# Two transformer layers: local attention, NF4 FFN, cross-attention, routed experts

A Trainium2 kernel in Tile, and a series of changes to it. Each change is traced through the code, then its result is given.

The kernel keeps sixteen [128, 512] blocks `xs` in SBUF and updates them in place through local attention, a feed-forward network with dequantised NF4 weights, cross-attention with int8-style rounding, and a mixture of 32 experts with six picks per token. TensorE does the matmuls and transposes into three two-slot PSUM pools, VectorE and ScalarE evacuate and normalise, and GpSimd does masks, `pow` and the indirect DMAs. The generators `attn`, `nf4`, `ffn`, `cross`, `moe_in` and `router` are advanced by `interleave`, so the code order of their steps is fixed when the kernel is built. Tokens are scattered by `slots` into the DRAM tile `xb`, each expert's rows are computed into `yb`, and the last loop gathers and weights them by `gates`. The framework derives all semaphores from tile accesses, and SBUF pools open and close as a stack, each sized by its tags times their slots.

## The inputs

The reference program's inputs, by name, type and shape:

~~~text
x: float32 [16, 128, 512]
ctx_2048: float32 [16, 128, 512]
L0_xattn_w_in: float32 [384, 128]
L0_xattn_b_in: float32 [384]
L0_xattn_w_out: float32 [128, 128]
L0_xattn_b_out: float32 [128]
L0_xattn_w_ct: float32 [128, 128]
L0_xattn_b_ct: float32 [128]
L0_ffn_weight1: bfloat16 [1408, 512]
L0_ffn_weight2: bfloat16 [1408, 512]
L0_ffn_weight3: bfloat16 [512, 1408]
L1_xattn_wq: float32 [512, 512]
L1_xattn_bq: float32 [512]
L1_xattn_wkv: float32 [1024, 512]
L1_xattn_bkv: float32 [1024]
L1_xattn_wp: float32 [512, 512]
L1_xattn_bp: float32 [512]
L1_ffn_gate_w: float32 [32, 512]
L1_ffn_bias: float32 [32]
L1_ffn_w_gate: float32 [32, 256, 512]
L1_ffn_w_up: float32 [32, 256, 512]
L1_ffn_w_down: float32 [32, 512, 256]
L1_ffn_sg: float32 [256, 512]
L1_ffn_su: float32 [256, 512]
L1_ffn_sd: float32 [512, 256]
~~~

## The kernel

This version passes the check below.

~~~python
from contextlib import ExitStack
import numpy as np
import concourse.bacc as bacc
import concourse.bass as bass
import concourse.tile as tile
from concourse import mybir
from concourse._compat import with_exitstack
from concourse.bass_utils import run_bass_kernel_spmd
from concourse.masks import make_identity
F32 = mybir.dt.float32
BF16 = mybir.dt.bfloat16
I32 = mybir.dt.int32
AF = mybir.ActivationFunctionType
ALU = mybir.AluOpType
AX = mybir.AxisListType
PSUM = bass.MemoryType.PSUM
DRAM = bass.MemoryType.DRAM
P = 128
NB = 16
D = 512
FF = 1408
NFC = FF // P
NE = 32
TOPK = 6
CAP = 192
INTER = 256
NU = NB // 2
NEG = -3.0e38
MAGIC = 12582912.0
FAR = 1048576.0
NF4_ABOVE = (
    -0.84765625, -0.609375, -0.458984375, -0.33984375, -0.2353515625, -0.138671875, -0.045654296875,
    0.039794921875, 0.1201171875, 0.203125, 0.291015625, 0.388671875, 0.5, 0.640625, 0.859375,
)
NF4_STEP = (
    0.3046875, 0.171875, 0.12890625, 0.109375, 0.1005859375, 0.09326171875, 0.09130859375,
    0.07958984375, 0.08154296875, 0.0849609375, 0.091796875, 0.103515625, 0.12109375, 0.16015625,
    0.27734375,
)
def interleave(*gens):
    live = [[g, w, 0.0] for g, w in gens]
    while live:
        entry = min(live, key=lambda e: e[2])
        entry[2] += entry[1]
        if next(entry[0], StopIteration) is StopIteration:
            live.remove(entry)
def chain(*gens):
    for g in gens:
        yield from g
@with_exitstack
def kernel_body(ctx: ExitStack, tc: tile.TileContext, t: dict, out: bass.AP):
    nc = tc.nc
    V, S, G, T = nc.vector, nc.scalar, nc.gpsimd, nc.tensor
    const = ctx.enter_context(tc.tile_pool(name="const", bufs=1))
    xpool = ctx.enter_context(tc.tile_pool(name="xpool", bufs=1))
    dram = ctx.enter_context(tc.tile_pool(name="dram", bufs=1, space=DRAM))
    ps_s = ctx.enter_context(tc.tile_pool(name="ps_s", bufs=2, space=PSUM))
    ps_t = ctx.enter_context(tc.tile_pool(name="ps_t", bufs=2, space=PSUM))
    ps_m = ctx.enter_context(tc.tile_pool(name="ps_m", bufs=2, space=PSUM))
    stat = ctx.enter_context(tc.tile_pool(name="stat", bufs=6))
    def wide():
        return ps_s.tile([P, 2, 512], F32, tag="wide", name="wide")
    def turned(dtype=F32):
        return ps_t.tile([P, 4, P], dtype, tag="turned", name="turned")
    def summed():
        return ps_m.tile([P, 512], F32, tag="summed", name="summed")
    ident = const.tile([P, P], F32, name="ident")
    make_identity(nc, ident)
    ident16 = const.tile([P, P], BF16, name="ident16")
    V.tensor_copy(ident16, ident)
    ones = const.tile([P, P], F32, name="ones")
    G.memset(ones, 1.0)
    before = const.tile([P, P], F32, name="before")
    G.memset(before, 1.0)
    G.affine_select(
        out=before, in_=before, compare_op=ALU.is_gt, fill=0.0, base=0, pattern=[[1, P]], channel_multiplier=-1
    )
    band = const.tile([P, 256], F32, name="band")
    G.memset(band, 0.0)
    G.affine_select(
        out=band, in_=band, compare_op=ALU.is_ge, fill=NEG, base=0, pattern=[[1, 256]], channel_multiplier=-1
    )
    G.affine_select(
        out=band, in_=band, compare_op=ALU.is_ge, fill=NEG, base=P, pattern=[[-1, 256]], channel_multiplier=1
    )
    minus_half = const.tile([P, 1], F32, name="minus_half")
    G.memset(minus_half, -0.5)
    xs = []
    for n in range(NB):
        xt = xpool.tile([P, D], F32, name=f"x{n}")
        nc.sync.dma_start(out=xt, in_=t["x"][n])
        xs.append(xt)
    def load(pool, name, shape, dtype=F32, view=None, queue=None):
        w = pool.tile(shape, dtype, name=f"{name}_sb")
        (queue or nc.scalar).dma_start(out=w, in_=view if view is not None else t[name])
        return w
    def layernorm(dst, src):
        st = stat.tile([P, 6], F32, name="bn_st")
        V.bn_stats(st, src)
        mv = stat.tile([P, 2], F32, name="bn_mv")
        V.bn_aggr(mv, st)
        ve = stat.tile([P, 1], F32, name="bn_ve")
        G.tensor_scalar(ve, mv[:, 1:2], 1e-5, None, ALU.add)
        rstd = stat.tile([P, 1], F32, name="bn_rstd")
        G.tensor_tensor(rstd, ve, minus_half, ALU.pow)
        V.tensor_scalar(dst, src, mv[:, 0:1], rstd, ALU.subtract, ALU.mult)
    def turn4(dst, src, copy):
        tp = turned()
        for c in range(4):
            T.transpose(tp[:, c, :], src[:, c * P : (c + 1) * P], ident)
        copy(dst, tp)
    def qdq(dst, src):
        am = stat.tile([P, 1], F32, name="q_am")
        V.tensor_reduce(am, src, AX.X, ALU.max, apply_absolute_value=True)
        s = stat.tile([P, 1], F32, name="q_s")
        V.tensor_scalar(s, am, 1.0 / 127.0, 1e-8, ALU.mult, ALU.max)
        rs = stat.tile([P, 1], F32, name="q_rs")
        V.reciprocal(rs, s)
        V.tensor_scalar(dst, src, rs, MAGIC, ALU.mult, ALU.add)
        V.tensor_scalar(dst, dst, -MAGIC, 127.0, ALU.add, ALU.min)
        V.tensor_scalar(dst, dst, -127.0, s, ALU.max, ALU.mult)
    def expert_weights(w):
        gate = w[:, : 2 * D].rearrange("p (c i) -> p c i", c=4)
        up = w[:, 2 * D : 4 * D].rearrange("p (c i) -> p c i", c=4)
        down = w[:, 4 * D :].rearrange("p (c i) -> p c i", c=2)
        return gate, up, down
    def silu_mul(dst, a, b, pool, name):
        th = pool.tile(list(a.shape), F32, name=name)
        S.activation(th, a, AF.Tanh, scale=0.5)
        V.scalar_tensor_tensor(th, th, 1.0, a, ALU.add, ALU.mult)
        V.scalar_tensor_tensor(dst, th, 0.5, b, ALU.mult, ALU.mult)
    def glu(dst, wg, wu, x, N, pool):
        ps = wide()
        for m, w in enumerate((wg, wu)):
            for i in range(2):
                for c in range(4):
                    T.matmul(
                        ps[:, m, i * N : (i + 1) * N], lhsT=w[:, c, i * P : (i + 1) * P], rhs=x[:, c, :],
                        start=(c == 0), stop=(c == 3),
                    )
        a, b = (ps[:, m, : 2 * N].rearrange("p (i n) -> p i n", i=2) for m in range(2))
        silu_mul(dst, a, b, pool, "glu_th")
    ab = ctx.enter_context(ExitStack())
    wab = ab.enter_context(tc.tile_pool(name="wab", bufs=1))
    act = ab.enter_context(tc.tile_pool(name="act", bufs=2))
    wqk = load(wab, "wqk", [P, 4, P])
    bqk = load(wab, "bqk", [P, 4])
    wv0 = load(wab, "wv0", [P, P])
    bv0 = load(wab, "bv0", [P, P])
    wo0 = load(wab, "wo0", [P, P])
    bo0 = load(wab, "bo0", [P, 1])
    wct = load(wab, "wct", [P, P])
    bct = load(wab, "bct", [P, 1])
    w1t = wab.tile([P, 4, FF], F32, name="w1t")
    w2t = wab.tile([P, 4, FF], F32, name="w2t")
    w3t = wab.tile([P, NFC, D], F32, name="w3t")
    def attn(n):
        xt = xs[n]
        enc = act.tile([P, D], F32, name="enc")
        nc.sync.dma_start(out=enc, in_=t["ctx"][n])
        xn = act.tile([P, D], F32, name="xn")
        layernorm(xn, xt)
        qk = act.tile([P, 4, D], F32, name="qk")
        for m in range(4):
            pq = summed()
            T.matmul(pq, lhsT=wqk[:, m, :], rhs=xn, start=True, stop=True)
            if m % 2 == 0:
                S.activation(qk[:, m, :], pq, AF.Identity, bias=bqk[:, m : m + 1])
            else:
                V.tensor_scalar(qk[:, m, :], pq, bqk[:, m : m + 1], None, ALU.add)
        va = act.tile([P, 5, 8, 17], F32, name="va")
        G.memset(va[:, :, :, 16:17], 1.0)
        pv = wide()
        for b in range(5):
            lo, hi = max(0, 128 * b - 64), min(D, 128 * b + 64)
            T.matmul(
                pv[: hi - lo, b // 4, (b % 4) * P : (b % 4 + 1) * P],
                lhsT=xn[:, lo:hi], rhs=wv0, start=True, stop=True,
            )
        heads = bv0.rearrange("p (h i) -> p h i", i=16)
        V.tensor_tensor(
            va[:64, 0, :, :16], pv[:64, 0, :P].rearrange("p (h i) -> p h i", i=16), heads[:64], ALU.add
        )
        V.tensor_tensor(
            va[:, 1:4, :, :16], pv[:, 0, P:].rearrange("p (b h i) -> p b h i", b=3, i=16),
            heads.unsqueeze(1).to_broadcast([P, 3, 8, 16]), ALU.add,
        )
        V.tensor_tensor(
            va[:64, 4, :, :16], pv[:64, 1, :P].rearrange("p (h i) -> p h i", i=16), heads[:64], ALU.add
        )
        yield
        ot = act.tile([P, D], F32, name="ot")
        for i in range(4):
            k0, k1 = max(0, 128 * i - 64), min(D, 128 * i + 192)
            W = k1 - k0
            m0 = 64 if i == 0 else 0
            parts = [(0, 64), (64, 192)] if i == 0 else [(0, 128), (128, W)]
            po = summed()
            for u in range(2):
                sc = wide()
                for jj in range(2):
                    j = 2 * u + jj
                    rows = slice(32 * j, 32 * j + 32)
                    for hg in range(2):
                        T.matmul(
                            sc[:, jj, hg * 256 : hg * 256 + W],
                            lhsT=qk[rows, hg, i * P : (i + 1) * P], rhs=qk[rows, 2 + hg, k0:k1],
                            start=True, stop=True,
                        )
                pr = act.tile([P, 4, 256], F32, name="pr", bufs=3)
                V.scalar_tensor_tensor(
                    pr[:, :, :W], sc.rearrange("p a (b w) -> p (a b) w", w=256)[:, :, :W], 0.25,
                    band[:, m0 : m0 + W].unsqueeze(1).to_broadcast([P, 4, W]), ALU.mult, ALU.add,
                )
                mx = stat.tile([P, 4], F32, name="mx")
                V.tensor_reduce(mx, pr[:, :, :W], AX.X, ALU.max)
                G.tensor_tensor(
                    pr[:, :, :W], pr[:, :, :W], mx.unsqueeze(2).to_broadcast([P, 4, W]), ALU.subtract
                )
                S.activation(pr[:, :, :W], pr[:, :, :W], AF.Exp)
                pts = []
                for c, (c0, c1) in enumerate(parts):
                    K = c1 - c0
                    tp = turned()
                    for a in range(4):
                        T.transpose(tp[:K, a, :], pr[:, a, c0:c1], ident)
                    pt = act.tile([P, 4, P], F32, name="pt", bufs=4)
                    S.copy(pt[:K], tp[:K])
                    pts.append((pt, K))
                for a in range(4):
                    h = 4 * (a % 2) + 2 * u + a // 2
                    for c, (pt, K) in enumerate(pts):
                        T.matmul(
                            po[:, h * 17 : h * 17 + 17], lhsT=pt[:K, a, :], rhs=va[:K, i + c, h, :],
                            start=(c == 0), stop=(c == 1),
                        )
            pov = po[:, : 8 * 17].rearrange("p (h i) -> p h i", i=17)
            rd = stat.tile([P, 8, 1], F32, name="rd")
            V.reciprocal(rd, pov[:, :, 16:17])
            o = act.tile([P, 8, 16], F32, name="o")
            V.tensor_tensor(o, pov[:, :, :16], rd.to_broadcast([P, 8, 16]), ALU.mult)
            tp = turned()
            T.transpose(tp[:, 0, :], o.rearrange("p h i -> p (h i)"), ident)
            V.tensor_copy(ot[:, i * P : (i + 1) * P], tp[:, 0, :])
            yield
        p1 = summed()
        T.matmul(p1, lhsT=wo0, rhs=ot, start=True, stop=True)
        y = act.tile([P, D], F32, name="y")
        S.activation(y, p1, AF.Relu, bias=bo0)
        G.tensor_tensor(y, y, enc, ALU.mult)
        p2 = summed()
        T.matmul(p2, lhsT=wct, rhs=y, start=True, stop=True)
        V.scalar_tensor_tensor(xt, p2, bct, xt, ALU.add, ALU.add)
        yield
    def nf4(pool, name, rows, cols, dst):
        nr, nk = rows // P, cols // 64
        blocks = nr * nk
        src = t[name]
        w = pool.tile([P, nr, cols], BF16, tag="nf4_w", name="nf4_w")
        nc.scalar.dma_start(out=w, in_=src.rearrange("(r p) c -> p r c", p=P))
        wb = w.rearrange("p r (k i) -> p (r k) i", i=64)
        s1 = pool.tile([P, blocks], BF16, name="nf4_s1")
        V.tensor_reduce(s1, wb, AX.X, ALU.max, apply_absolute_value=True)
        yield
        flat = dram.tile([rows * nk], BF16, name=f"{name}_s1")
        as_rows = flat.rearrange("(r p k) -> p r k", p=P, k=nk)
        nc.sync.dma_start(out=as_rows, in_=s1.rearrange("p (r k) -> p r k", k=nk))
        NS = rows * nk // P
        sb = pool.tile([NS, 2, 64], BF16, name="nf4_sb")
        nc.sync.dma_start(out=sb, in_=flat.rearrange("(p a s) -> p a s", a=2, s=64))
        part = stat.tile([P, 1], F32, name="nf4_part")
        V.tensor_reduce(part, s1, AX.X, ALU.add)
        pm = summed()
        T.matmul(pm[:, 0:1], lhsT=ones, rhs=part, start=True, stop=True)
        mean = stat.tile([P, 1], BF16, name="nf4_mean")
        V.tensor_scalar(mean, pm[:, 0:1], 1.0 / (rows * nk), None, ALU.mult)
        r1 = pool.tile([P, blocks], F32, name="nf4_r1")
        V.reciprocal(r1, s1)
        V.tensor_tensor(wb, wb, r1.unsqueeze(2).to_broadcast([P, blocks, 64]), ALU.mult)
        yield
        cen = pool.tile([NS, 2, 64], BF16, name="nf4_cen")
        V.tensor_scalar(cen, sb, mean[:NS], None, ALU.subtract)
        am = stat.tile([NS, 2], F32, name="nf4_am")
        V.tensor_reduce(am, cen, AX.X, ALU.max, apply_absolute_value=True)
        V.reciprocal(am, am)
        qf = stat.tile([NS, 2], BF16, name="nf4_qf")
        V.tensor_scalar(qf, am, 128.0, None, ALU.mult)
        rqf = stat.tile([NS, 2], F32, name="nf4_rqf")
        V.reciprocal(rqf, qf)
        V.tensor_tensor(cen, cen, qf.unsqueeze(2).to_broadcast([NS, 2, 64]), ALU.mult)
        q = pool.tile([NS, 2, 64], F32, name="nf4_q")
        V.tensor_scalar(q, cen, MAGIC, -MAGIC, ALU.add, ALU.add)
        V.tensor_scalar(q, q, -128.0, 127.0, ALU.max, ALU.min)
        V.tensor_tensor(cen, q, rqf.unsqueeze(2).to_broadcast([NS, 2, 64]), ALU.mult)
        V.tensor_scalar(cen, cen, mean[:NS], None, ALU.add)
        back = dram.tile([rows * nk], BF16, name=f"{name}_back")
        nc.sync.dma_start(out=back.rearrange("(p a s) -> p a s", a=2, s=64), in_=cen)
        deq = pool.tile([P, blocks], BF16, name="nf4_deq")
        nc.sync.dma_start(
            out=deq.rearrange("p (r k) -> p r k", k=nk), in_=back.rearrange("(r p k) -> p r k", p=P, k=nk)
        )
        yield
        level = pool.tile([P, nr, cols], BF16, tag="nf4_level", name="nf4_level")
        step = pool.tile([P, nr, cols], BF16, tag="nf4_step", name="nf4_step")
        V.tensor_scalar(level, w, NF4_ABOVE[0], NF4_STEP[0], ALU.is_gt, ALU.mult)
        V.tensor_scalar(level, level, -1.0, None, ALU.add)
        for j in range(1, 15):
            V.tensor_scalar(step, w, NF4_ABOVE[j], NF4_STEP[j], ALU.is_gt, ALU.mult)
            V.tensor_tensor(level, level, step, ALU.add)
            yield
        lb = level.rearrange("p r (k i) -> p (r k) i", i=64)
        V.tensor_tensor(lb, lb, deq.unsqueeze(2).to_broadcast([P, blocks, 64]), ALU.mult)
        yield
        if nr == 4:
            for c in range(cols // P):
                tp = turned(BF16)
                for r in range(4):
                    T.transpose(tp[:, r, :], level[:, r, c * P : (c + 1) * P], ident16)
                S.copy(dst[:, c, :].rearrange("p (r f) -> p r f", r=4), tp)
                yield
        else:
            for r in range(nr):
                tp = turned(BF16)
                for c in range(4):
                    T.transpose(tp[:, c, :], level[:, r, c * P : (c + 1) * P], ident16)
                S.copy(dst[:, :, r * P : (r + 1) * P], tp)
                yield
    with tc.tile_pool(name="nf4", bufs=1) as pool:
        interleave(
            (chain(
                nf4(pool, "w1", FF, D, w1t), nf4(pool, "w2", FF, D, w2t), nf4(pool, "w3", D, FF, w3t)
            ), 1.0),
            (chain(*(attn(n) for n in range(6))), 2.0),
        )
    ffp = ab.enter_context(tc.tile_pool(name="ffp", bufs=2))
    def ffn(u):
        xt2 = ffp.tile([P, 4, 2 * P], F32, name="f_xt")
        for nn in range(2):
            xn = ffp.tile([P, D], F32, name="f_xn")
            layernorm(xn, xs[2 * u + nn])
            turn4(xt2[:, :, nn * P : (nn + 1) * P], xn, V.tensor_copy)
        yield
        h = ffp.tile([P, NFC, 2 * P], F32, name="f_h", bufs=1)
        for f in range(NFC):
            ab2 = wide()
            for m, w in enumerate((w1t, w2t)):
                for c in range(4):
                    T.matmul(
                        ab2[:, m, : 2 * P], lhsT=w[:, c, f * P : (f + 1) * P], rhs=xt2[:, c, :],
                        start=(c == 0), stop=(c == 3),
                    )
            silu_mul(h[:, f, :], ab2[:, 0, : 2 * P], ab2[:, 1, : 2 * P], ffp, "f_th")
            yield
        for nn in range(2):
            po = summed()
            for f in range(NFC):
                T.matmul(
                    po, lhsT=h[:, f, nn * P : (nn + 1) * P], rhs=w3t[:, f, :],
                    start=(f == 0), stop=(f == NFC - 1),
                )
            xt = xs[2 * u + nn]
            V.tensor_tensor(xt, xt, po, ALU.add)
            yield
    interleave(
        (chain(*(attn(n) for n in range(6, NB))), 1.6),
        (chain(*(ffn(u) for u in range(NU))), 1.0),
    )
    ab.close()
    cd = ctx.enter_context(ExitStack())
    wcd = cd.enter_context(tc.tile_pool(name="wcd", bufs=1))
    route = cd.enter_context(tc.tile_pool(name="route", bufs=1))
    ahead = wcd.tile([P, 6 * D], F32, name="ahead")
    nc.sync.dma_start(out=ahead, in_=t["experts"][0])
    xb = dram.tile([NE * CAP, D], F32, name="xb")
    yb = dram.tile([NE * CAP, D], F32, name="yb")
    slots = route.tile([P, NB, TOPK], I32, name="slots")
    gates = route.tile([P, NB, TOPK], F32, name="gates")
    with ExitStack() as cx:
        wc = cx.enter_context(tc.tile_pool(name="wc", bufs=1))
        cp = cx.enter_context(tc.tile_pool(name="cp", bufs=2))
        rp = cx.enter_context(tc.tile_pool(name="rp", bufs=1))
        wk1 = load(wc, "wk1", [P, 4, D])
        wv1 = load(wc, "wv1", [P, 4, D])
        bq1 = load(wc, "bq1", [P, 4])
        bk1 = load(wc, "bk1", [P, 4])
        bv1 = load(wc, "bv1", [P, D])
        bp1 = load(wc, "bp1", [P, D])
        gw = load(wc, "gw", [P, 4, NE])
        gb = load(wc, "gb", [P, NE])
        shared = load(wc, "shared", [P, 6 * D])
        wq1 = wc.tile([P, 4, D], F32, name="wq1t")
        wp1 = wc.tile([P, 4, D], F32, name="wp1t")
        zero = wc.tile([P, D], F32, name="zero")
        G.memset(zero, 0.0)
        rows = NE * CAP // P
        nc.sync.dma_start(
            out=xb.rearrange("(p r) d -> p r d", r=rows), in_=zero.unsqueeze(1).to_broadcast([P, rows, D])
        )
        first = wc.tile([P, NE], F32, name="first")
        G.iota(first, pattern=[[CAP, NE]], base=-int(FAR), channel_multiplier=0, allow_small_or_imprecise_dtypes=True)
        kth = wc.tile([P, TOPK, NE], F32, name="kth")
        G.iota(kth, pattern=[[1, TOPK], [0, NE]], base=1, channel_multiplier=0, allow_small_or_imprecise_dtypes=True)
        taken = wc.tile([P, NE], F32, name="taken")
        G.memset(taken, 0.0)
        for name, dst in (("wq1", wq1), ("wp1", wp1)):
            for oc in range(4):
                w = cp.tile([P, D], F32, name="w_q", tag="c_ctx")
                nc.scalar.dma_start(out=w, in_=t[name][oc * P : (oc + 1) * P])
                qdq(w, w)
                turn4(dst[:, :, oc * P : (oc + 1) * P], w, S.copy)
        def cross(u):
            ct = cp.tile([P, 4, 2 * P], F32, name="c_ct")
            xt2 = cp.tile([P, 4, 2 * P], F32, name="c_xt")
            for nn in range(2):
                c1 = cp.tile([P, D], F32, name="c_ctx", tag="c_ctx")
                nc.sync.dma_start(out=c1, in_=t["ctx"][2 * u + nn])
                turn4(ct[:, :, nn * P : (nn + 1) * P], c1, S.copy)
                xn = cp.tile([P, D], F32, name="c_xn")
                layernorm(xn, xs[2 * u + nn])
                qdq(xn, xn)
                turn4(xt2[:, :, nn * P : (nn + 1) * P], xn, V.tensor_copy)
            yield
            kt = cp.tile([P, 4, 2 * P], F32, name="c_kt")
            qt = cp.tile([P, 4, 2 * P], F32, name="c_qt")
            for dst, w, b, x in ((kt, wk1, bk1, ct), (qt, wq1, bq1, xt2)):
                for oc in range(4):
                    pm = summed()
                    for c in range(4):
                        T.matmul(
                            pm[:, : 2 * P], lhsT=w[:, c, oc * P : (oc + 1) * P], rhs=x[:, c, :],
                            start=(c == 0), stop=(c == 3),
                        )
                    S.activation(dst[:, oc, :], pm[:, : 2 * P], AF.Identity, bias=b[:, oc : oc + 1])
                yield
            for nn in range(2):
                n = 2 * u + nn
                cols = slice(nn * P, (nn + 1) * P)
                pm = summed()
                for c in range(4):
                    T.matmul(pm, lhsT=ct[:, c, cols], rhs=wv1[:, c, :], start=(c == 0), stop=(c == 3))
                va = cp.tile([P, 16, 33], F32, name="c_va")
                G.memset(va[:, :, 32:33], 1.0)
                V.tensor_tensor(
                    va[:, :, :32], pm.rearrange("p (h i) -> p h i", i=32),
                    bv1.rearrange("p (h i) -> p h i", i=32), ALU.add,
                )
                o = cp.tile([P, D], F32, name="c_o")
                oh = o.rearrange("p (c j i) -> p j c i", c=4, i=32)
                for m in range(2):
                    sc = wide()
                    for jj in range(2):
                        r = slice(64 * m + 32 * jj, 64 * m + 32 * jj + 32)
                        for c in range(4):
                            T.matmul(
                                sc[:, jj, c * P : (c + 1) * P], lhsT=qt[r, c, cols], rhs=kt[r, c, cols],
                                start=True, stop=True,
                            )
                    sv = sc.rearrange("p a (b w) -> p (a b) w", w=P)
                    mx = stat.tile([P, 8], F32, name="c_mx")
                    V.tensor_reduce(mx, sv, AX.X, ALU.max)
                    pr = cp.tile([P, 8, P], F32, name="c_pr")
                    V.tensor_tensor(pr, sv, mx.unsqueeze(2).to_broadcast([P, 8, P]), ALU.subtract)
                    S.activation(pr, pr, AF.Exp, scale=1.0 / float(np.sqrt(32.0)))
                    po = summed()
                    for half in range(2):
                        tp = turned()
                        for a in range(4):
                            T.transpose(tp[:, a, :], pr[:, 4 * half + a, :], ident)
                        pt = cp.tile([P, 4, P], F32, name="c_pt", bufs=3)
                        S.copy(pt, tp)
                        for a in range(4):
                            k = 4 * half + a
                            T.matmul(
                                po[:, k * 33 : k * 33 + 33], lhsT=pt[:, a, :], rhs=va[:, 4 * a + 2 * m + half, :],
                                start=True, stop=True,
                            )
                    pov = po[:, : 8 * 33].rearrange("p (j c i) -> p j c i", j=2, i=33)
                    rd = stat.tile([P, 2, 4, 1], F32, name="c_rd")
                    V.reciprocal(rd, pov[:, :, :, 32:33])
                    V.tensor_tensor(
                        oh[:, 2 * m : 2 * m + 2], pov[:, :, :, :32], rd.to_broadcast([P, 2, 4, 32]), ALU.mult
                    )
                    yield
                qdq(o, o)
                ot = cp.tile([P, 4, P], F32, name="c_ot")
                turn4(ot, o, V.tensor_copy)
                pm = summed()
                for c in range(4):
                    T.matmul(pm, lhsT=ot[:, c, :], rhs=wp1[:, c, :], start=(c == 0), stop=(c == 3))
                xt = xs[n]
                G.tensor_tensor(xt, xt, bp1, ALU.add)
                V.tensor_tensor(xt, xt, pm, ALU.add)
                yield
        sg, su, sd = expert_weights(shared)
        def router(g, logits, hns):
            sh = [P, 4, NE]
            def new(name):
                return rp.tile(sh, F32, name=name)
            e, v, ln, m, sco = new("r_e"), new("r_v"), new("r_ln"), new("r_m"), new("r_sco")
            V.scalar_tensor_tensor(e, logits, -1.0, logits, ALU.mult, ALU.min)
            S.activation(e, e, AF.Exp)
            V.tensor_scalar(v, e, 1.0, None, ALU.add)
            S.activation(ln, v, AF.Ln)
            V.tensor_scalar(v, v, -1.0, None, ALU.add)
            V.tensor_scalar(m, v, 0.0, None, ALU.is_equal)
            V.tensor_tensor(v, v, m, ALU.add)
            V.reciprocal(v, v)
            V.tensor_tensor(ln, ln, v, ALU.mult)
            V.tensor_tensor(ln, ln, m, ALU.add)
            V.tensor_tensor(ln, ln, e, ALU.mult)
            V.scalar_tensor_tensor(sco, logits, 0.0, ln, ALU.max, ALU.add)
            half = new("r_half")
            G.memset(half, 0.5)
            G.tensor_tensor(sco, sco, half, ALU.pow)
            yield
            bia = new("r_bia")
            V.tensor_tensor(bia, sco, gb.unsqueeze(1).to_broadcast(sh), ALU.add)
            top = rp.tile([P, 4, 8], F32, name="r_top")
            for q in range(4):
                V.max(top[:, q, :], bia[:, q, :])
            least = top[:, :, TOPK - 1 : TOPK].to_broadcast(sh)
            sel, eq = new("r_sel"), new("r_eq")
            V.tensor_tensor(sel, bia, least, ALU.is_gt)
            V.tensor_tensor(eq, bia, least, ALU.is_equal)
            def running(src, a, b):
                for d in (1, 2, 4, 8, 16):
                    dst = a if src is not a else b
                    V.tensor_copy(dst[:, :, :d], src[:, :, :d])
                    V.tensor_tensor(dst[:, :, d:], src[:, :, d:], src[:, :, : NE - d], ALU.add)
                    src = dst
                return src
            room = rp.tile([P, 4], F32, name="r_room")
            V.tensor_reduce(room, sel, AX.X, ALU.add)
            V.tensor_scalar(room, room, -1.0, float(TOPK), ALU.mult, ALU.add)
            ra, rb = new("r_ra"), new("r_rb")
            cum = running(eq, ra, rb)
            V.tensor_tensor(m, cum, room.unsqueeze(2).to_broadcast(sh), ALU.is_le)
            V.tensor_tensor(m, m, eq, ALU.mult)
            V.tensor_tensor(sel, sel, m, ALU.add)
            yield
            w = new("r_w")
            V.tensor_tensor(w, sco, sel, ALU.mult)
            ws = rp.tile([P, 4], F32, name="r_ws")
            V.tensor_reduce(ws, w, AX.X, ALU.add)
            V.reciprocal(ws, ws)
            V.tensor_scalar(ws, ws, 1.5, None, ALU.mult)
            V.tensor_tensor(w, w, ws.unsqueeze(2).to_broadcast(sh), ALU.mult)
            pc = summed()
            flat = sel.rearrange("p q e -> p (q e)")
            T.matmul(pc[:, :P], lhsT=before, rhs=flat, start=True, stop=True)
            T.matmul(pc[:, P : 2 * P], lhsT=ones, rhs=flat, start=True, stop=True)
            pos = new("r_pos")
            for q in range(4):
                V.tensor_tensor(pos[:, q, :], taken, pc[:, q * NE : (q + 1) * NE], ALU.add)
                V.tensor_tensor(taken, taken, pc[:, P + q * NE : P + (q + 1) * NE], ALU.add)
            V.tensor_scalar(m, pos, float(CAP), None, ALU.is_lt)
            V.tensor_tensor(sel, sel, m, ALU.mult)
            V.tensor_tensor(pos, pos, first.unsqueeze(1).to_broadcast(sh), ALU.add)
            yield
            cum = running(sel, ra, rb)
            V.tensor_tensor(cum, cum, sel, ALU.mult)
            wide4 = [P, 4, TOPK, NE]
            pick = rp.tile(wide4, F32, name="r_pick")
            V.tensor_tensor(
                pick, cum.unsqueeze(2).to_broadcast(wide4), kth.unsqueeze(1).to_broadcast(wide4), ALU.is_equal
            )
            got = rp.tile(wide4, F32, name="r_got")
            sf = rp.tile([P, 4, TOPK], F32, name="r_sf")
            V.tensor_tensor(got, pick, pos.unsqueeze(2).to_broadcast(wide4), ALU.mult)
            V.tensor_reduce(sf, got, AX.X, ALU.add)
            V.tensor_scalar(slots[:, 4 * g : 4 * g + 4, :], sf, FAR, None, ALU.add)
            V.tensor_tensor(got, pick, w.unsqueeze(2).to_broadcast(wide4), ALU.mult)
            V.tensor_reduce(gates[:, 4 * g : 4 * g + 4, :], got, AX.X, ALU.add)
            for q in range(4):
                for k in range(TOPK):
                    G.indirect_dma_start(
                        out=xb[:, :],
                        out_offset=bass.IndirectOffsetOnAxis(ap=slots[:, 4 * g + q, k : k + 1], axis=0),
                        in_=hns[q], in_offset=None, bounds_check=NE * CAP - 1, oob_is_err=False,
                    )
            yield
        state = {}
        def moe_in(u):
            if u % 2 == 0:
                state["logits"] = cp.tile([P, 4, NE], F32, name="m_logits")
                state["hns"] = []
            logits, hns = state["logits"], state["hns"]
            ht = cp.tile([P, 4, 2 * P], F32, name="m_ht", bufs=1)
            for nn in range(2):
                hn = cp.tile([P, D], F32, name="m_hn", bufs=5)
                layernorm(hn, xs[2 * u + nn])
                turn4(ht[:, :, nn * P : (nn + 1) * P], hn, S.copy)
                pm = summed()
                for c in range(4):
                    T.matmul(
                        pm[:, :NE], lhsT=ht[:, c, nn * P : (nn + 1) * P], rhs=gw[:, c, :],
                        start=(c == 0), stop=(c == 3),
                    )
                V.tensor_copy(logits[:, len(hns), :], pm[:, :NE])
                hns.append(hn)
            yield
            si = cp.tile([P, 2, 2 * P], F32, name="m_si")
            glu(si, sg, su, ht, 2 * P, cp)
            V.tensor_scalar(si, si, -10.0, 10.0, ALU.max, ALU.min)
            yield
            for nn in range(2):
                pm = summed()
                for c in range(2):
                    T.matmul(
                        pm, lhsT=si[:, c, nn * P : (nn + 1) * P], rhs=sd[:, c, :], start=(c == 0), stop=(c == 1)
                    )
                xt = xs[2 * u + nn]
                V.tensor_tensor(xt, xt, pm, ALU.add)
            yield
            if u % 2 == 1:
                yield from router(u // 2, logits, hns)
        interleave((chain(*(chain(cross(u), moe_in(u)) for u in range(NU))), 1.0))
    with tc.tile_pool(name="ep", bufs=2) as ep:
        for e2 in range(NE // 2):
            rows = slice(2 * e2 * CAP, (2 * e2 + 2) * CAP)
            xe = ep.tile([P, 3, D], F32, name="e_x")
            nc.sync.dma_start(out=xe, in_=xb[rows].rearrange("(r p) d -> p r d", p=P))
            xt = ep.tile([P, 4, 2 * CAP], F32, name="e_xt")
            for r in range(3):
                turn4(xt[:, :, r * P : (r + 1) * P], xe[:, r, :], S.copy if r % 2 else V.tensor_copy)
            for a in range(2):
                e = 2 * e2 + a
                w = ahead
                if e:
                    w = ep.tile([P, 6 * D], F32, name="e_w", bufs=3)
                    nc.sync.dma_start(out=w, in_=t["experts"][e])
                wg, wu, wd = expert_weights(w)
                h = ep.tile([P, 2, CAP], F32, name="e_h")
                glu(h, wg, wu, xt[:, :, a * CAP : (a + 1) * CAP], CAP, ep)
                for s0, s1 in ((0, P), (P, CAP)):
                    pm = summed()
                    for c in range(2):
                        T.matmul(pm[: s1 - s0], lhsT=h[:, c, s0:s1], rhs=wd[:, c, :], start=(c == 0), stop=(c == 1))
                    y = ep.tile([P, D], F32, name="e_y", bufs=4)
                    (S.copy if s0 else V.tensor_copy)(y[: s1 - s0], pm[: s1 - s0])
                    nc.sync.dma_start(out=yb[e * CAP + s0 : e * CAP + s1], in_=y[: s1 - s0])
    with tc.tile_pool(name="op", bufs=1) as op:
        bufs = []
        for b in range(4):
            got = op.tile([P, TOPK, D], F32, name=f"o_got{b}")
            (V if b % 2 else G).memset(got, 0.0)
            bufs.append(got)
        for n in range(NB):
            got, xt = bufs[n % 4], xs[n]
            for k in range(TOPK):
                G.indirect_dma_start(
                    out=got[:, k, :], out_offset=None, in_=yb[:, :],
                    in_offset=bass.IndirectOffsetOnAxis(ap=slots[:, n, k : k + 1], axis=0),
                    bounds_check=NE * CAP - 1, oob_is_err=False,
                )
            for k in range(TOPK):
                V.scalar_tensor_tensor(xt, got[:, k, :], gates[:, n, k : k + 1], xt, ALU.mult, ALU.add)
            nc.sync.dma_start(out=out[n], in_=xt)
def chunks(w):
    return w.reshape(-1, P, w.shape[1]).transpose(1, 0, 2)
def packed(gate, up, down):
    parts = [
        w.transpose(0, 2, 1).reshape(len(w), -1, P, w.shape[1]).transpose(0, 2, 1, 3).reshape(len(w), P, -1)
        for w in (gate, up, down)
    ]
    return np.concatenate(parts, axis=2)
def kernel(**inputs):
    i = {k: np.asarray(v) for k, v in inputs.items()}
    w_in, b_in = i["L0_xattn_w_in"], i["L0_xattn_b_in"]
    wqk = np.zeros((4, 4, 32, P), w_in.dtype)
    wqk[:, :, :16] = w_in[: 2 * P].reshape(4, 4, 16, P)
    bqk = np.zeros((4, 4, 32), b_in.dtype)
    bqk[:, :, :16] = b_in[: 2 * P].reshape(4, 4, 16)
    arrays = {
        "x": i["x"],
        "ctx": i["ctx_2048"],
        "wqk": wqk.reshape(4, P, P).transpose(2, 0, 1),
        "bqk": bqk.reshape(4, P).T,
        "wv0": w_in[2 * P :].T,
        "bv0": np.broadcast_to(b_in[2 * P :], (P, P)),
        "wo0": i["L0_xattn_w_out"].T,
        "bo0": i["L0_xattn_b_out"].reshape(P, 1),
        "wct": i["L0_xattn_w_ct"],
        "bct": i["L0_xattn_b_ct"].reshape(P, 1),
        "w1": i["L0_ffn_weight1"],
        "w2": i["L0_ffn_weight2"],
        "w3": i["L0_ffn_weight3"],
        "wq1": i["L1_xattn_wq"],
        "wp1": i["L1_xattn_wp"],
        "wk1": chunks(i["L1_xattn_wkv"][:D].T),
        "wv1": chunks(i["L1_xattn_wkv"][D:].T),
        "bq1": i["L1_xattn_bq"].reshape(4, P).T,
        "bk1": i["L1_xattn_bkv"][:D].reshape(4, P).T,
        "bv1": np.broadcast_to(i["L1_xattn_bkv"][D:], (P, D)),
        "bp1": np.broadcast_to(i["L1_xattn_bp"], (P, D)),
        "gw": chunks(i["L1_ffn_gate_w"].T),
        "gb": np.broadcast_to(i["L1_ffn_bias"], (P, NE)),
        "shared": packed(i["L1_ffn_sg"][None], i["L1_ffn_su"][None], i["L1_ffn_sd"][None])[0],
        "experts": packed(i["L1_ffn_w_gate"], i["L1_ffn_w_up"], i["L1_ffn_w_down"]),
    }
    arrays = {f"{k}_dram": np.ascontiguousarray(v) for k, v in arrays.items()}
    nc = bacc.Bacc("TRN2", target_bir_lowering=False, num_devices=1)
    t = {
        k[: -len("_dram")]: nc.dram_tensor(k, a.shape, mybir.dt.from_np(a.dtype), kind="ExternalInput").ap()
        for k, a in arrays.items()
    }
    out = nc.dram_tensor("out_dram", (NB, P, D), F32, kind="ExternalOutput").ap()
    with tile.TileContext(nc) as tc:
        kernel_body(tc, t, out)
    r = run_bass_kernel_spmd(nc, [arrays], core_ids=[0])
    return r.results[0]["out_dram"]
~~~

## The check

Each version is built for the chip and then run in the instruction-level simulator with its race detector on. The run must end, and the outputs must be finite and agree with the reference within bounds. A version can fail by a data race (a PSUM bank conflict among them), a semaphore race, a deadlock, NaN or inf, wrong values, a read of memory that it has not written, or a refusal by the build. The simulator fills memory that was never written with NaN and refuses most reads of bytes that still belong to an earlier tile. Tile gives a tile its slot at its first write; tiles of one tag take their slots in the order in which the code first writes them, while other ready work may be reordered; a deadlock over slots is found when the kernel is built.

## Change 1, to the kernel above

This one passes the check and is taken as given; a later change starts from it.

~~~diff
--- before.py
+++ after.py
@@ -332,7 +332,7 @@
             ), 1.0),
             (chain(*(attn(n) for n in range(6))), 2.0),
         )
-    ffp = ab.enter_context(tc.tile_pool(name="ffp", bufs=2))
+    ffp = ab.enter_context(tc.tile_pool(name="ffp", bufs=2, reuse_waits="tile"))
     def ffn(u):
         xt2 = ffp.tile([P, 4, 2 * P], F32, name="f_xt")
         for nn in range(2):
@@ -367,8 +367,8 @@
     )
     ab.close()
     cd = ctx.enter_context(ExitStack())
-    wcd = cd.enter_context(tc.tile_pool(name="wcd", bufs=1))
-    route = cd.enter_context(tc.tile_pool(name="route", bufs=1))
+    wcd = cd.enter_context(tc.tile_pool(name="wcd", bufs=1, reuse_waits="tile"))
+    route = cd.enter_context(tc.tile_pool(name="route", bufs=1, reuse_waits="tile"))
     ahead = wcd.tile([P, 6 * D], F32, name="ahead")
     nc.sync.dma_start(out=ahead, in_=t["experts"][0])
     xb = dram.tile([NE * CAP, D], F32, name="xb")
@@ -509,9 +509,7 @@
             V.tensor_tensor(ln, ln, m, ALU.add)
             V.tensor_tensor(ln, ln, e, ALU.mult)
             V.scalar_tensor_tensor(sco, logits, 0.0, ln, ALU.max, ALU.add)
-            half = new("r_half")
-            G.memset(half, 0.5)
-            G.tensor_tensor(sco, sco, half, ALU.pow)
+            S.activation(sco, sco, AF.Sqrt)
             yield
             bia = new("r_bia")
             V.tensor_tensor(bia, sco, gb.unsqueeze(1).to_broadcast(sh), ALU.add)
@@ -614,8 +612,12 @@
             yield
             if u % 2 == 1:
                 yield from router(u // 2, logits, hns)
-        interleave((chain(*(chain(cross(u), moe_in(u)) for u in range(NU))), 1.0))
-    with tc.tile_pool(name="ep", bufs=2) as ep:
+        for u in range(NU + 1):
+            both = [(cross(u), 1.0)] if u < NU else []
+            if u:
+                both.append((moe_in(u - 1), 2.0))
+            interleave(*both)
+    with tc.tile_pool(name="ep", bufs=2, reuse_waits="tile") as ep:
         for e2 in range(NE // 2):
             rows = slice(2 * e2 * CAP, (2 * e2 + 2) * CAP)
             xe = ep.tile([P, 3, D], F32, name="e_x")
@@ -639,7 +641,7 @@
                     y = ep.tile([P, D], F32, name="e_y", bufs=4)
                     (S.copy if s0 else V.tensor_copy)(y[: s1 - s0], pm[: s1 - s0])
                     nc.sync.dma_start(out=yb[e * CAP + s0 : e * CAP + s1], in_=y[: s1 - s0])
-    with tc.tile_pool(name="op", bufs=1) as op:
+    with tc.tile_pool(name="op", bufs=1, reuse_waits="tile") as op:
         bufs = []
         for b in range(4):
             got = op.tile([P, TOPK, D], F32, name=f"o_got{b}")
~~~

## Change 2, to the kernel above

~~~diff
--- before.py
+++ after.py
@@ -369,8 +369,7 @@
     cd = ctx.enter_context(ExitStack())
     wcd = cd.enter_context(tc.tile_pool(name="wcd", bufs=1))
     route = cd.enter_context(tc.tile_pool(name="route", bufs=1))
-    ahead = wcd.tile([P, 6 * D], F32, name="ahead")
-    nc.sync.dma_start(out=ahead, in_=t["experts"][0])
+    wex = cd.enter_context(tc.tile_pool(name="wex", bufs=2))
     xb = dram.tile([NE * CAP, D], F32, name="xb")
     yb = dram.tile([NE * CAP, D], F32, name="yb")
     slots = route.tile([P, NB, TOPK], I32, name="slots")
@@ -458,7 +457,7 @@
                     sv = sc.rearrange("p a (b w) -> p (a b) w", w=P)
                     mx = stat.tile([P, 8], F32, name="c_mx")
                     V.tensor_reduce(mx, sv, AX.X, ALU.max)
-                    pr = cp.tile([P, 8, P], F32, name="c_pr")
+                    pr = cp.tile([P, 8, P], F32, name="c_pr", bufs=3)
                     V.tensor_tensor(pr, sv, mx.unsqueeze(2).to_broadcast([P, 8, P]), ALU.subtract)
                     S.activation(pr, pr, AF.Exp, scale=1.0 / float(np.sqrt(32.0)))
                     po = summed()
@@ -625,10 +624,8 @@
                 turn4(xt[:, :, r * P : (r + 1) * P], xe[:, r, :], S.copy if r % 2 else V.tensor_copy)
             for a in range(2):
                 e = 2 * e2 + a
-                w = ahead
-                if e:
-                    w = ep.tile([P, 6 * D], F32, name="e_w", bufs=3)
-                    nc.sync.dma_start(out=w, in_=t["experts"][e])
+                w = wex.tile([P, 6 * D], F32, name="e_w")
+                nc.sync.dma_start(out=w, in_=t["experts"][e])
                 wg, wu, wd = expert_weights(w)
                 h = ep.tile([P, 2, CAP], F32, name="e_h")
                 glu(h, wg, wu, xt[:, :, a * CAP : (a + 1) * CAP], CAP, ep)
~~~

The change replaces `ahead` and the three-slot `e_w` of `ep` with a two-slot `e_w` in a new pool `wex`, and gives `c_pr` three slots. Two things are to be checked: whether each `e_w` load waits for the matmuls of the expert two before it, and whether `wex`, `wc`, `cp` and `rp` fit together in SBUF with the outer pools.

`w = wex.tile([P, 6 * D], F32, name="e_w")` is first written by the `nc.sync` DMA, 32 times over two slots, so expert `e` takes the slot of expert `e - 2`. That earlier tile is read by 16 matmuls in `glu` and four with `rhs=wd[:, c, :]`, and its release depends on all 20. Each load therefore waits for them, and this place holds.

`wex` is opened on `cd` before `wc` and stays open through `cross`, so its 2 × 12 = 24 KiB per partition count there, although its first load is traced after `cx` closes. The outer pools `const`, `xpool` and `stat` take 2.78 + 32 + 3 = 37.78 KiB, `route` 0.75, `wc` 51.69, and `wcd` now holds no tile. `cp` takes 89.125 plus 4 for the third `c_pr` slot, 93.125.

These add up to 207.34 KiB. Usable SBUF is 224 − 16 = 208 KiB, which leaves less than 1 KiB. `rp` needs thirteen 512-byte tiles, two of 3 KiB and 288 B, or 12.78 KiB, so its placement is refused.

Verdict: the build refuses it.

Result: the version was refused by the build.

~~~text
ValueError: Not enough space for pool "rp" with 12.78125 kb per partition, max_allocated=0 in MemoryType.SB. There was 0.5 kb per partition left
  Pool allocated at kernel.py:380
  line 706, in kernel: kernel_body(tc, t, out)
~~~

## Change 3, to the kernel above

~~~diff
--- before.py
+++ after.py
@@ -369,8 +369,7 @@
     cd = ctx.enter_context(ExitStack())
     wcd = cd.enter_context(tc.tile_pool(name="wcd", bufs=1))
     route = cd.enter_context(tc.tile_pool(name="route", bufs=1))
-    ahead = wcd.tile([P, 6 * D], F32, name="ahead")
-    nc.sync.dma_start(out=ahead, in_=t["experts"][0])
+    wex = cd.enter_context(tc.tile_pool(name="wex", bufs=2))
     xb = dram.tile([NE * CAP, D], F32, name="xb")
     yb = dram.tile([NE * CAP, D], F32, name="yb")
     slots = route.tile([P, NB, TOPK], I32, name="slots")
@@ -404,7 +403,7 @@
         G.memset(taken, 0.0)
         for name, dst in (("wq1", wq1), ("wp1", wp1)):
             for oc in range(4):
-                w = cp.tile([P, D], F32, name="w_q", tag="c_ctx")
+                w = cp.tile([P, D], F32, name="w_q", tag="w_q")
                 nc.scalar.dma_start(out=w, in_=t[name][oc * P : (oc + 1) * P])
                 qdq(w, w)
                 turn4(dst[:, :, oc * P : (oc + 1) * P], w, S.copy)
@@ -412,7 +411,7 @@
             ct = cp.tile([P, 4, 2 * P], F32, name="c_ct")
             xt2 = cp.tile([P, 4, 2 * P], F32, name="c_xt")
             for nn in range(2):
-                c1 = cp.tile([P, D], F32, name="c_ctx", tag="c_ctx")
+                c1 = cp.tile([P, D], F32, name="c_ctx")
                 nc.sync.dma_start(out=c1, in_=t["ctx"][2 * u + nn])
                 turn4(ct[:, :, nn * P : (nn + 1) * P], c1, S.copy)
                 xn = cp.tile([P, D], F32, name="c_xn")
@@ -585,9 +584,9 @@
                 state["logits"] = cp.tile([P, 4, NE], F32, name="m_logits")
                 state["hns"] = []
             logits, hns = state["logits"], state["hns"]
-            ht = cp.tile([P, 4, 2 * P], F32, name="m_ht", bufs=1)
+            ht = cp.tile([P, 4, 2 * P], F32, name="m_ht")
             for nn in range(2):
-                hn = cp.tile([P, D], F32, name="m_hn", bufs=5)
+                hn = cp.tile([P, D], F32, name="m_hn", bufs=6)
                 layernorm(hn, xs[2 * u + nn])
                 turn4(ht[:, :, nn * P : (nn + 1) * P], hn, S.copy)
                 pm = summed()
@@ -625,10 +624,8 @@
                 turn4(xt[:, :, r * P : (r + 1) * P], xe[:, r, :], S.copy if r % 2 else V.tensor_copy)
             for a in range(2):
                 e = 2 * e2 + a
-                w = ahead
-                if e:
-                    w = ep.tile([P, 6 * D], F32, name="e_w", bufs=3)
-                    nc.sync.dma_start(out=w, in_=t["experts"][e])
+                w = wex.tile([P, 6 * D], F32, name="e_w")
+                nc.sync.dma_start(out=w, in_=t["experts"][e])
                 wg, wu, wd = expert_weights(w)
                 h = ep.tile([P, 2, CAP], F32, name="e_h")
                 glu(h, wg, wu, xt[:, :, a * CAP : (a + 1) * CAP], CAP, ep)
~~~

The change moves all expert weights into a two-slot pool `wex`, separates the tags `w_q` and `c_ctx`, and adds a slot each to `m_ht` and `m_hn`. Two things are to be checked: whether all pools open during `cross` and `moe_in` fit in SBUF together, and whether each `m_hn` tile keeps its slot until the router's scatters have read it.

`const`, `xpool` and `stat` take 2.78 + 32 + 3 = 37.78 KiB per partition and `route` takes 0.75. `wex` is open from before `wc`, and its two `e_w` slots of 12 KiB take 24, while `wcd` is empty. `wc` takes 51.69, chiefly four 8 KiB weights and the 12 KiB `shared`. So 114.22 KiB are taken when `cp` is placed.

`cp` took 89.125 KiB. The tag `w_q` adds two slots of 2 KiB, the second `m_ht` slot adds 4 KiB, and the sixth `m_hn` slot adds 2, so `cp` needs 99.125. The sum of 213.34 KiB exceeds the 224 − 16 = 208 KiB of usable SBUF. `cp` is refused, and `rp` with its further 12.78 KiB is not reached.

The `m_hn` order is sound in itself. A pair of `moe_in` calls fills four of six slots, each tile is read by `TOPK` scatters as `in_=hns[q]`, and its release depends on all six. A later `layernorm` into that slot waits for them, but the build has already ended at `cp`.

Verdict: the build refuses it.

Result: the version was refused by the build.

~~~text
ValueError: Not enough space for pool "cp" with 99.125 kb per partition, max_allocated=0 in MemoryType.SB. There was 93.625 kb per partition left
  Pool allocated at kernel.py:379
  line 706, in kernel: kernel_body(tc, t, out)
~~~

## Change 4, on top of change 1

This one passes the check and is taken as given; later changes start from it.

~~~diff
--- before.py
+++ after.py
@@ -376,9 +376,9 @@
     slots = route.tile([P, NB, TOPK], I32, name="slots")
     gates = route.tile([P, NB, TOPK], F32, name="gates")
     with ExitStack() as cx:
-        wc = cx.enter_context(tc.tile_pool(name="wc", bufs=1))
-        cp = cx.enter_context(tc.tile_pool(name="cp", bufs=2))
-        rp = cx.enter_context(tc.tile_pool(name="rp", bufs=1))
+        wc = cx.enter_context(tc.tile_pool(name="wc", bufs=1, reuse_waits="tile"))
+        cp = cx.enter_context(tc.tile_pool(name="cp", bufs=2, reuse_waits="tile"))
+        rp = cx.enter_context(tc.tile_pool(name="rp", bufs=1, reuse_waits="tile"))
         wk1 = load(wc, "wk1", [P, 4, D])
         wv1 = load(wc, "wv1", [P, 4, D])
         bq1 = load(wc, "bq1", [P, 4])
@@ -458,7 +458,7 @@
                     sv = sc.rearrange("p a (b w) -> p (a b) w", w=P)
                     mx = stat.tile([P, 8], F32, name="c_mx")
                     V.tensor_reduce(mx, sv, AX.X, ALU.max)
-                    pr = cp.tile([P, 8, P], F32, name="c_pr")
+                    pr = cp.tile([P, 8, P], F32, name="c_pr", bufs=3)
                     V.tensor_tensor(pr, sv, mx.unsqueeze(2).to_broadcast([P, 8, P]), ALU.subtract)
                     S.activation(pr, pr, AF.Exp, scale=1.0 / float(np.sqrt(32.0)))
                     po = summed()
~~~

## Change 5, on top of change 4

~~~diff
--- before.py
+++ after.py
@@ -404,7 +404,7 @@
         G.memset(taken, 0.0)
         for name, dst in (("wq1", wq1), ("wp1", wp1)):
             for oc in range(4):
-                w = cp.tile([P, D], F32, name="w_q", tag="c_ctx")
+                w = cp.tile([P, D], F32, name="w_q", tag="w_q")
                 nc.scalar.dma_start(out=w, in_=t[name][oc * P : (oc + 1) * P])
                 qdq(w, w)
                 turn4(dst[:, :, oc * P : (oc + 1) * P], w, S.copy)
@@ -458,7 +458,7 @@
                     sv = sc.rearrange("p a (b w) -> p (a b) w", w=P)
                     mx = stat.tile([P, 8], F32, name="c_mx")
                     V.tensor_reduce(mx, sv, AX.X, ALU.max)
-                    pr = cp.tile([P, 8, P], F32, name="c_pr", bufs=3)
+                    pr = cp.tile([P, 8, P], F32, name="c_pr")
                     V.tensor_tensor(pr, sv, mx.unsqueeze(2).to_broadcast([P, 8, P]), ALU.subtract)
                     S.activation(pr, pr, AF.Exp, scale=1.0 / float(np.sqrt(32.0)))
                     po = summed()
~~~

The change gives the `w_q` tiles their own tag in `cp` and returns `c_pr` to the pool's two slots. Two things are to be checked: whether the added `w_q` slots and the remaining `c_pr` slots fit in SBUF with the other open pools, and whether each `c_pr` slot is rewritten only after the transposes of its previous tile.

`w_q` tiles are [128, 512] in fp32, 2 KiB per partition, and their own tag gets the two slots of `cp`, so it adds 4 KiB. `c_pr` tiles are 4 KiB each, and going from three slots to two gives 4 KiB back. `cp` stays at 93.125 KiB. The pools `const`, `xpool` and `stat` take 37.78, `wcd` 12, `route` 0.75, `wc` 51.69 and `rp`, without `r_half`, 12.28. The sum is 207.625 KiB, and 224 − 16 = 208 are usable, so all pools fit.

`cross(u)` writes four `c_pr` tiles, one for each `nn` and `m`. The first writer is the subtracting `V.tensor_tensor`, `AF.Exp` rewrites it in place, and eight `T.transpose` calls read it. The third tile takes the first one's slot, and its `V.tensor_tensor` waits for a release that depends on those eight transposes. They in turn need `turned` slots, freed by `S.copy(pt, tp)`, which needs `c_pt` slots, freed by earlier matmuls into `po`. None of these needs the third `c_pr` tile, so the wait is always met and no live bytes are overwritten.

Verdict: it passes the check.

Result: the version passed the check.
